# Per-column scratch for the multiply-reduce dot products in a raw Bass candidate-attention kernel

A Trainium2 kernel in raw Bass, reviewed for correctness before it was run.

## The reference

~~~python
import numpy as np
import jax
import jax.numpy as jnp
def _softmax(x, axis=-1):
    return jax.nn.softmax(x, axis=axis)
def _gelu(x):
    return jax.nn.gelu(x, approximate=True)
def _silu(x):
    return jax.nn.silu(x)
def _sigmoid(x):
    return jax.nn.sigmoid(x)
def _layernorm(x, axis=-1, eps=1e-05):
    m = jnp.mean(x, axis=axis, keepdims=True)
    v = jnp.var(x, axis=axis, keepdims=True)
    return (x - m) / jnp.sqrt(v + eps)
def _scatter_add(tgt, idx, src, axis=0):
    return tgt.at[idx].add(src)
def _segment_sum(src, seg, n):
    return jax.ops.segment_sum(src, seg, n)
kernel_name = 'mk_rec_standalone_d1_rec_r8_511369'
def setup_inputs(seed: int=0):
    np.random.seed(seed)
    _w = jnp.asarray
    def _rec_inputs():
        import jax
        import jax.numpy as jnp
        _rk = jax.random.key(seed)
        r_candidate_news_vector = -0.000392918 + 0.999932 * jax.random.normal(jax.random.fold_in(_rk, 1), (512, 64, 256), jnp.float32)
        r_clicked_news_vector = 2.81802e-05 + 1.00001 * jax.random.normal(jax.random.fold_in(_rk, 2), (512, 64, 256), jnp.float32)
        r_mask_cand = jax.random.bernoulli(jax.random.fold_in(_rk, 3), 0.5074, (512, 64))
        r_mask_hist = jax.random.bernoulli(jax.random.fold_in(_rk, 4), 0.5117, (512, 64))
        return (r_candidate_news_vector, r_clicked_news_vector, r_mask_cand, r_mask_hist)
    r_candidate_news_vector, r_clicked_news_vector, r_mask_cand, r_mask_hist = _rec_inputs()
    def _L0_rec_setup():
        import jax, jax.numpy as jnp
        import numpy as np
        B, C, H, D, HID = (1024, 64, 64, 256, 256)
        key = jax.random.key(seed)
        k1, k2, k3, k4, k5, k6, k7, k8 = jax.random.split(key, 8)
        candidate_news_vector = jax.random.normal(k1, (B, C, D), dtype=jnp.float32)
        clicked_news_vector = jax.random.normal(k2, (B, H, D), dtype=jnp.float32)
        mask_cand = jax.random.randint(k3, (B, C), 0, 2).astype(bool).at[:, 0].set(True)
        mask_hist = jax.random.randint(k4, (B, H), 0, 2).astype(bool).at[:, 0].set(True)
        s1 = 1.0 / np.sqrt(2 * D)
        s2 = 1.0 / np.sqrt(HID)
        W1 = jax.random.uniform(k5, (HID, 2 * D), minval=-s1, maxval=s1, dtype=jnp.float32)
        b1 = jax.random.uniform(k6, (HID,), minval=-s1, maxval=s1, dtype=jnp.float32)
        W2 = jax.random.uniform(k7, (1, HID), minval=-s2, maxval=s2, dtype=jnp.float32)
        b2 = jax.random.uniform(k8, (1,), minval=-s2, maxval=s2, dtype=jnp.float32)
        return {'candidate_news_vector': candidate_news_vector, 'clicked_news_vector': clicked_news_vector, 'mask_cand': mask_cand, 'mask_hist': mask_hist, 'W1': W1, 'b1': b1, 'W2': W2, 'b2': b2}
    _L0_rec_all = _L0_rec_setup()
    _L0_rec_in = {k: v for k, v in _L0_rec_all.items() if k in ('W1', 'b1', 'W2', 'b2')}
    del _L0_rec_all
    return {'r_candidate_news_vector': r_candidate_news_vector, 'r_clicked_news_vector': r_clicked_news_vector, 'r_mask_cand': r_mask_cand, 'r_mask_hist': r_mask_hist, 'L0_rec_W1': _L0_rec_in['W1'], 'L0_rec_b1': _L0_rec_in['b1'], 'L0_rec_W2': _L0_rec_in['W2'], 'L0_rec_b2': _L0_rec_in['b2']}
def reference(r_candidate_news_vector, r_clicked_news_vector, r_mask_cand, r_mask_hist, L0_rec_W1, L0_rec_b1, L0_rec_W2, L0_rec_b2):
    import jax
    import jax.numpy as jnp
    def _L0_rec_ref(candidate_news_vector, clicked_news_vector, mask_cand, mask_hist, W1, b1, W2, b2):
        import jax, jax.numpy as jnp
        import numpy as np
        B, C, H, D, HID = (1024, 64, 64, 256, 256)
        d = candidate_news_vector.shape[-1]
        w2 = W2[0]
        v_c = W1[:, :d].T @ w2
        v_h = W1[:, d:].T @ w2
        bias = jnp.dot(w2, b1) + b2[0]
        scores = jnp.einsum('bcd,d->bc', candidate_news_vector, v_c)[:, :, None] + jnp.einsum('bhd,d->bh', clicked_news_vector, v_h)[:, None, :] + bias
        neg = jnp.finfo(scores.dtype).min
        scores = jnp.where(mask_hist[:, None, :], scores, neg)
        weights = jax.nn.softmax(scores, axis=-1)
        weights = jnp.where(mask_cand[:, :, None], weights, 0.0)
        user_vector = jnp.einsum('bch,bhd->bcd', weights, clicked_news_vector)
        return user_vector
    y = _L0_rec_ref(r_candidate_news_vector, r_clicked_news_vector, r_mask_cand, r_mask_hist, L0_rec_W1, L0_rec_b1, L0_rec_W2, L0_rec_b2)
    return y
_drawn_inputs = setup_inputs
def setup_inputs(seed=0):
    import zlib
    import numpy as np
    out = dict(_drawn_inputs(seed))
    spreads = {}
    factors = {}
    for name, (base, spread) in spreads.items():
        noise = np.random.default_rng([zlib.crc32(name.encode()), seed]).standard_normal(out[name].shape)
        drawn = base * np.exp(spread * noise) if base else spread * noise
        out[name] = jnp.asarray(drawn.astype(out[name].dtype))
    for name, factor in factors.items():
        out[name] = (out[name] * factor).astype(out[name].dtype)
    return out
~~~

## The kernel before

This version failed with a data race:

~~~text
RaceCondition: Single-core race (core 0)
WRITE(product) without proper synchronization with prior op WRITE(product) which is DVE instruction #10, but this WRITE is only synchronized with DVE instructions through #9.
Prior Instruction I-192 : DVE TENSOR_TENSOR_REDUCE wait:S[clicked_in0]>=16 out=[dt.float32@product_set:[[256, 128], [1, 256]], dt.float32@s_h0_set:[[8, 128], [1, 1]]] in=[dt.float32@clicked0_set:[[2048, 128], [1, 256]], dt.float32@v_sb_set+256:[[512, 128], [1, 256]], 0, 1] isa_opcode=174 verify=True op_name=TENSOR_TENSOR_REDUCE rd1_en=True subdim=0 shape=CustomDveShape.TTSS imm2=0.0 row=1 perf_max=0 stateful=False 
Current Instruction I-193 : DVE TENSOR_TENSOR_REDUCE out=[dt.float32@product_set:[[256, 128], [1, 256]], dt.float32@s_h0_set+1:[[8, 128], [1, 1]]] in=[dt.float32@clicked0_set+256:[[2048, 128], [1, 256]], dt.float32@v_sb_set+256:[[512, 128], [1, 256]], 0, 1] isa_opcode=174 verify=True op_name=TENSOR_TENSOR_REDUCE rd1_en=True subdim=0 shape=CustomDveShape.TTSS imm2=0.0 row=1 perf_max=0 stateful=False 
~~~

~~~python
from contextlib import ExitStack
import concourse.bass as bass
from concourse import mybir
ALU = mybir.AluOpType
ACT = mybir.ActivationFunctionType
F32 = mybir.dt.float32
U8 = mybir.dt.uint8
AX_X = mybir.AxisListType.X
P = 128
PAIRS = 8
UNROLL = 4
CAP = 2.0 ** 126
def candidate_attention_kernel(
    nc: bass.Bass,
    cand: bass.AP,
    clicked: bass.AP,
    mask_cand: bass.AP,
    mask_hist: bass.AP,
    w1: bass.AP,
    b1: bass.AP,
    w2: bass.AP,
    b2: bass.AP,
    identity: bass.AP,
    same_parity: bass.AP,
    place_candidate: bass.AP,
    place_batch: bass.AP,
    out: bass.AP,
):
    B, C, D = cand.shape
    H = clicked.shape[1]
    HID = w1.shape[0]
    KT = HID // P
    NPAIR = B // 2
    CHUNKS = NPAIR // PAIRS
    ROUNDS = CHUNKS // UNROLL
    EIGHTH = 2 * C * PAIRS // P
    MT = NPAIR // P
    BANKS = PAIRS // 2
    assert 2 * H == P and 2 * C == P and 2 * D == 512 and PAIRS * C == 512
    clicked_v = clicked.rearrange("(k i b) h d -> k (b h) i d", i=PAIRS, b=2)
    out_v = out.rearrange("(k i b) c d -> k (b c) i d", i=PAIRS, b=2)
    cand_v = cand.rearrange("(k n) (q j) d -> k (n q) (j d)", n=2 * PAIRS, j=EIGHTH)
    with ExitStack() as ctx:
        def sb(name, shape, dt=F32):
            return ctx.enter_context(nc.sbuf_tensor(name, shape, dt))
        def ps(name):
            return ctx.enter_context(nc.psum_tensor(name, [P, 512], F32))
        def sem(name):
            return ctx.enter_context(nc.semaphore(name))
        clicked_sb = [sb(f"clicked{u}", [P, PAIRS, D]) for u in range(UNROLL)]
        cand_sb = [sb(f"cand{u}", [P, EIGHTH, D]) for u in range(UNROLL)]
        out_sb = [sb(f"out{u}", [P, PAIRS, D]) for u in range(UNROLL)]
        ident = sb("ident", [P, P])
        parity = sb("parity", [P, P])
        neg_place_c = sb("neg_place_c", [P, PAIRS, 8])
        place_b = sb("place_b", [PAIRS, PAIRS, 2, 8])
        ones_row = sb("ones_row", [1, P])
        ones_col = sb("ones_col", [P, 1])
        w1_sb = sb("w1_sb", [P, KT, 2 * D])
        w2_sb = sb("w2_sb", [P, KT])
        w2_wide = sb("w2_wide", [P, KT, P])
        b1_sb = sb("b1_sb", [P, KT])
        b2_sb = sb("b2_sb", [1, 1])
        v_sb = sb("v_sb", [P, 2 * D])
        bias_sb = sb("bias_sb", [P, 1])
        hist_u8 = sb("hist_u8", [P, MT, P], U8)
        keep_u8 = sb("keep_u8", [P, MT, P], U8)
        hist_f = sb("hist_f", [P, MT, P])
        keep_f = sb("keep_f", [P, MT, P])
        cap = sb("cap", [P, NPAIR])
        keep = sb("keep", [P, NPAIR])
        product = sb("product", [P, D])
        s_h = [sb(f"s_h{u}", [P, PAIRS]) for u in range(2)]
        s_hm = [sb(f"s_hm{u}", [P, PAIRS]) for u in range(2)]
        s_c = [sb(f"s_c{u}", [P, EIGHTH]) for u in range(2)]
        top = [sb(f"top{u}", [PAIRS, 2]) for u in range(2)]
        top_placed = [sb(f"top_placed{u}", [PAIRS, PAIRS, 2, 8]) for u in range(2)]
        top_c = [sb(f"top_c{u}", [P, 1]) for u in range(2)]
        shift = [sb(f"shift{u}", [P, EIGHTH]) for u in range(2)]
        shift_placed = [sb(f"shift_placed{u}", [P, PAIRS, 8, EIGHTH]) for u in range(2)]
        weights = [sb(f"weights{u}", [P, PAIRS, P]) for u in range(2)]
        inv_sum = [sb(f"inv_sum{u}", [P, PAIRS]) for u in range(2)]
        scale = [sb(f"scale{u}", [P, PAIRS]) for u in range(2)]
        user_ps = [ps(f"user_ps{n}") for n in range(BANKS)]
        exponent_ps = ps("exponent_ps")
        turned_ps = ps("turned_ps")
        top_ps = ps("top_ps")
        sum_ps = ps("sum_ps")
        clicked_in = [sem(f"clicked_in{u}") for u in range(UNROLL)]
        cand_in = [sem(f"cand_in{u}") for u in range(UNROLL)]
        stored = [sem(f"stored{u}") for u in range(UNROLL)]
        weights_in = sem("weights_in")
        consts_in = sem("consts_in")
        masks_in = sem("masks_in")
        zeroed = sem("zeroed")
        w2_ready = sem("w2_ready")
        v_ready = sem("v_ready")
        v_copied = sem("v_copied")
        masks_cast = sem("masks_cast")
        masks_turned = sem("masks_turned")
        masks_ready = sem("masks_ready")
        h_dots = sem("h_dots")
        c_dots = sem("c_dots")
        h_masked = sem("h_masked")
        h_turned = sem("h_turned")
        top_found = sem("top_found")
        top_spread = sem("top_spread")
        top_ready = sem("top_ready")
        top_copied = sem("top_copied")
        shifted = sem("shifted")
        placed = sem("placed")
        exponents = sem("exponents")
        exp_done = sem("exp_done")
        sums_ready = sem("sums_ready")
        inverted = sem("inverted")
        scale_ready = sem("scale_ready")
        users_ready = sem("users_ready")
        users_taken = sem("users_taken")
        block = ctx.enter_context(nc.Block())
        @block.sync
        def _(sp):
            sp.dma_start(w2_sb[:], w2.rearrange("a (p t) -> (a p) t", t=KT)).then_inc(weights_in, 16)
            sp.dma_start(w1_sb[:], w1.rearrange("(p t) n -> p t n", t=KT)).then_inc(weights_in, 16)
            sp.dma_start(b1_sb[:], b1.rearrange("(p t) -> p t", t=KT)).then_inc(weights_in, 16)
            sp.dma_start(b2_sb[:], b2.rearrange("(a n) -> a n", a=1)).then_inc(weights_in, 16)
            def load(k, u, again):
                if again:
                    sp.wait_ge(users_ready, BANKS * (k - UNROLL + 1))
                sp.dma_start(clicked_sb[u][:], clicked_v[k]).then_inc(clicked_in[u], 16)
                if again:
                    sp.wait_ge(c_dots, k - UNROLL + 1)
                sp.dma_start(cand_sb[u][:], cand_v[k]).then_inc(cand_in[u], 16)
            def store(k, u):
                sp.wait_ge(users_taken, BANKS * (k + 1))
                sp.dma_start(out_v[k], out_sb[u][:]).then_inc(stored[u], 16)
            load(0, 0, False)
            sp.dma_start(ident[:], identity).then_inc(consts_in, 16)
            sp.dma_start(parity[:], same_parity).then_inc(consts_in, 16)
            sp.dma_start(neg_place_c[:], place_candidate).then_inc(consts_in, 16)
            sp.dma_start(place_b[:], place_batch).then_inc(consts_in, 16)
            half = mask_hist.rearrange("(t p b) h -> p t (b h)", p=P, b=2)
            sp.dma_start(hist_u8[:], half).then_inc(masks_in, 16)
            half = mask_cand.rearrange("(t p b) h -> p t (b h)", p=P, b=2)
            sp.dma_start(keep_u8[:], half).then_inc(masks_in, 16)
            for u in range(1, UNROLL):
                load(u, u, False)
            with sp.Fori(0, ROUNDS - 1) as g:
                for u in range(UNROLL):
                    k = g * UNROLL + u
                    load(k + UNROLL, u, True)
                    store(k, u)
            for u in range(UNROLL):
                store(CHUNKS - UNROLL + u, u)
            for u in range(UNROLL):
                sp.wait_ge(stored[u], 16 * ROUNDS)
        @block.gpsimd
        def _(pool):
            for u in range(2):
                nc.gpsimd.memset(weights[u][:], 0.0).then_inc(zeroed, 1)
        @block.vector
        def _(dve):
            nc.vector.memset(ones_row[:], 1.0)
            nc.vector.memset(ones_col[:], 1.0)
            dve.wait_ge(weights_in, 64)
            nc.vector.tensor_copy(w2_wide[:], w2_sb[:].unsqueeze(2).to_broadcast([P, KT, P])).then_inc(w2_ready, 1)
            dve.wait_ge(v_ready, 1)
            nc.vector.tensor_copy(v_sb[:], exponent_ps[:]).then_inc(v_copied, 1)
            nc.vector.tensor_copy(bias_sb[:], top_ps[:, 0:1]).then_inc(v_copied, 1)
            dve.wait_ge(masks_in, 32)
            nc.vector.tensor_copy(hist_f[:], hist_u8[:]).then_inc(masks_cast, 1)
            nc.vector.tensor_copy(keep_f[:], keep_u8[:]).then_inc(masks_cast, 1)
            dve.wait_ge(masks_turned, 2 * MT)
            nc.vector.tensor_scalar(cap[:], user_ps[0][:, 0:NPAIR], 0.5, 2.0 * CAP, ALU.subtract,
                                    ALU.mult).then_inc(masks_ready, 1)
            nc.vector.tensor_copy(keep[:], user_ps[1][:, 0:NPAIR]).then_inc(masks_ready, 1)
            dve.wait_ge(v_copied, 2)
            dve.wait_ge(masks_ready, 2)
            def dot(data, j, v0, total, u, init):
                return nc.vector.tensor_tensor_reduce(
                    out=product[:], in0=data[:, j, :], in1=v_sb[:, v0:v0 + D], scale=1.0, scalar=init,
                    op0=ALU.mult, op1=ALU.add, accum_out=total[u][:, j:j + 1])
            def clicked_dots(k, u, lo, hi):
                if lo == 0:
                    dve.wait_ge(clicked_in[u], 16 * (k // UNROLL + 1) if isinstance(k, int) else rnd(k, u))
                for j in range(lo, hi):
                    last = dot(clicked_sb[u], j, D, s_h, u % 2, 0.0)
                if hi == PAIRS:
                    last.then_inc(h_dots, 1)
            def rnd(k, u):
                return (k - u) * (16 // UNROLL) + 16
            def masked(k, u):
                dve.wait_ge(h_dots, k + 1)
                nc.vector.tensor_tensor(s_hm[u % 2][:], s_h[u % 2][:], cap[:, bass.ds(k * PAIRS, PAIRS)],
                                        ALU.min).then_inc(h_masked, 1)
            def cand_dots(k, u, lo, hi):
                if lo == 0:
                    dve.wait_ge(cand_in[u], rnd(k, u))
                for j in range(lo, hi):
                    last = dot(cand_sb[u], j, 0, s_c, u % 2, bias_sb[:, 0:1])
                if hi == EIGHTH:
                    last.then_inc(c_dots, 1)
            def batch_top(k, u):
                dve.wait_ge(h_turned, k + 1)
                nc.vector.tensor_reduce(top[u % 2][:], turned_ps[0:PAIRS, 0:P].rearrange("i (b h) -> i b h", b=2),
                                        AX_X, ALU.max).then_inc(top_found, 1)
                dve.wait_ge(top_found, k + 1)
                nc.vector.tensor_tensor(
                    top_placed[u % 2][:].rearrange("k i b q -> k i (b q)").rearrange("k i (b q) -> k i b q", b=2),
                    place_b[:], top[u % 2][:].unsqueeze(1).unsqueeze(3).to_broadcast([PAIRS, PAIRS, 2, 8]),
                    ALU.mult).then_inc(top_spread, 1)
            def candidate_shift(k, u):
                dve.wait_ge(top_ready, k + 1)
                nc.vector.tensor_copy(top_c[u % 2][:], top_ps[:, 0:1]).then_inc(top_copied, 1)
                dve.wait_ge(top_copied, k + 1)
                dve.wait_ge(c_dots, k + 1)
                nc.vector.scalar_tensor_tensor(out=shift[u % 2][:], in0=s_c[u % 2][:], scalar=top_c[u % 2][:, 0:1],
                                               in1=s_c[u % 2][:], op0=ALU.add, op1=ALU.subtract).then_inc(shifted, 1)
                dve.wait_ge(shifted, k + 1)
                nc.vector.tensor_tensor(
                    shift_placed[u % 2][:],
                    neg_place_c[:].unsqueeze(3).to_broadcast([P, PAIRS, 8, EIGHTH]),
                    shift[u % 2][:].unsqueeze(1).unsqueeze(1).to_broadcast([P, PAIRS, 8, EIGHTH]),
                    ALU.mult).then_inc(placed, 1)
            def row_scale(k, u):
                dve.wait_ge(sums_ready, k + 1)
                nc.vector.reciprocal(inv_sum[u % 2][:], sum_ps[:, 0:PAIRS]).then_inc(inverted, 1)
                dve.wait_ge(inverted, k + 1)
                nc.vector.tensor_tensor(scale[u % 2][:], inv_sum[u % 2][:], keep[:, bass.ds(k * PAIRS, PAIRS)],
                                        ALU.mult).then_inc(scale_ready, 1)
            def step(k, u, behind1, behind2):
                clicked_dots(k, u, 0, 4)
                if behind2:
                    row_scale(k - 2, u - 2)
                clicked_dots(k, u, 4, PAIRS)
                masked(k, u)
                if behind1:
                    candidate_shift(k - 1, u - 1)
                cand_dots(k, u, 0, 4)
                batch_top(k, u)
                cand_dots(k, u, 4, EIGHTH)
            dve.wait_ge(consts_in, 64)
            for u in range(UNROLL):
                step(u, u, u >= 1, u >= 2)
            with dve.Fori(1, ROUNDS) as g:
                for u in range(UNROLL):
                    step(g * UNROLL + u, u, True, True)
            row_scale(CHUNKS - 2, 0)
            candidate_shift(CHUNKS - 1, 1)
            row_scale(CHUNKS - 1, 1)
        @block.tensor
        def _(pe):
            pe.wait_ge(w2_ready, 1)
            for t in range(KT):
                nc.tensor.matmul(exponent_ps[:], w2_wide[:, t, :], w1_sb[:, t, :], start=(t == 0), stop=(t == KT - 1))
            for t in range(KT):
                nc.tensor.matmul(top_ps[:, 0:1], w2_wide[:, t, :], b1_sb[:, t:t + 1], start=(t == 0), stop=False)
            nc.tensor.matmul(top_ps[:, 0:1], ones_row[:], b2_sb[:], start=False, stop=True).then_inc(v_ready, 1)
            pe.wait_ge(consts_in, 64)
            pe.wait_ge(masks_cast, 2)
            for n, flat in enumerate((hist_f, keep_f)):
                for t in range(MT):
                    nc.tensor.transpose(user_ps[n][:, t * P:(t + 1) * P], flat[:, t, :], ident[:]).then_inc(masks_turned, 1)
            pe.wait_ge(masks_ready, 2)
            def turn_scores(k, u):
                pe.wait_ge(h_masked, k + 1)
                nc.tensor.transpose(turned_ps[0:PAIRS, 0:P], s_hm[u % 2][:], ident[:]).then_inc(h_turned, 1)
            def spread_top(k, u):
                pe.wait_ge(top_spread, k + 1)
                nc.tensor.matmul(top_ps[:, 0:1], top_placed[u % 2][:].rearrange("k i b q -> k (i b q)"),
                                 ones_col[0:PAIRS, :], start=True, stop=True).then_inc(top_ready, 1)
            def spread_exponents(k, u, again):
                pe.wait_ge(placed, k + 1)
                if again:
                    pe.wait_ge(exp_done, k)
                nc.tensor.matmul(exponent_ps[:], parity[:], shift_placed[u % 2][:].rearrange("p i q j -> p (i q j)"),
                                 start=True, stop=False)
                nc.tensor.matmul(exponent_ps[:], ident[:], s_hm[u % 2][:].unsqueeze(2).to_broadcast([P, PAIRS, C]),
                                 start=False, stop=True).then_inc(exponents, 1)
            def products(k, u, again):
                pe.wait_ge(exp_done, k + 1)
                if again:
                    pe.wait_ge(inverted, k)
                for i in range(PAIRS):
                    last = nc.tensor.matmul(sum_ps[:, i:i + 1], weights[u % 2][:, i, :], ones_col[:], start=True, stop=True)
                last.then_inc(sums_ready, 1)
                for n in range(BANKS):
                    if again:
                        pe.wait_ge(users_taken, BANKS * (k - 1) + n + 1)
                    for i in (2 * n, 2 * n + 1):
                        last = nc.tensor.matmul(user_ps[n][:, (i % 2) * D:(i % 2 + 1) * D], weights[u % 2][:, i, :],
                                                clicked_sb[u][:, i, :], start=True, stop=True)
                    last.then_inc(users_ready, 1)
            def step(k, u, behind1, behind2):
                turn_scores(k, u)
                if behind1:
                    spread_exponents(k - 1, u - 1, behind2)
                spread_top(k, u)
                if behind1:
                    products(k - 1, (u - 1) % UNROLL, behind2)
            for u in range(UNROLL):
                step(u, u, u >= 1, u >= 2)
            with pe.Fori(1, ROUNDS) as g:
                for u in range(UNROLL):
                    step(g * UNROLL + u, u, True, True)
            spread_exponents(CHUNKS - 1, UNROLL - 1, True)
            products(CHUNKS - 1, UNROLL - 1, True)
        @block.scalar
        def _(act):
            def exponentials(k, u):
                act.wait_ge(exponents, k + 1)
                e = exponent_ps[:].rearrange("p (i c) -> p i c", c=C)
                nc.scalar.activation(weights[u % 2][0:H, :, 0:C], e[0:H], ACT.Exp)
                nc.scalar.activation(weights[u % 2][H:P, :, C:2 * C], e[H:P], ACT.Exp).then_inc(exp_done, 1)
            def take_users(k, u, again):
                act.wait_ge(scale_ready, k + 1)
                if again is not None:
                    act.wait_ge(stored[u], again)
                for n in range(BANKS):
                    act.wait_ge(users_ready, BANKS * k + n + 1)
                    for i in (2 * n, 2 * n + 1):
                        last = nc.scalar.activation(out_sb[u][:, i, :], user_ps[n][:, (i % 2) * D:(i % 2 + 1) * D],
                                                    ACT.Copy, scale=scale[u % 2][:, i:i + 1])
                    last.then_inc(users_taken, 1)
            act.wait_ge(zeroed, 2)
            for u in range(UNROLL):
                exponentials(u, u)
                if u >= 1:
                    take_users(u - 1, u - 1, None)
            with act.Fori(1, ROUNDS) as g:
                for u in range(UNROLL):
                    exponentials(g * UNROLL + u, u)
                    if u == 0:
                        take_users(g * UNROLL - 1, UNROLL - 1, 16 * (g - 1))
                    else:
                        take_users(g * UNROLL + u - 1, u - 1, 16 * g)
            take_users(CHUNKS - 1, UNROLL - 1, 16 * (ROUNDS - 1))
_INS = ["r_candidate_news_vector", "r_clicked_news_vector", "r_mask_cand", "r_mask_hist",
        "L0_rec_W1", "L0_rec_b1", "L0_rec_W2", "L0_rec_b2"]
def _placements():
    import numpy as np
    p = np.arange(P)
    ident = np.eye(P, dtype=np.float32)
    parity = (((p[:, None] // 8) % 2) == (p[None, :] // 64)).astype(np.float32)
    place_c = -((p[:, None, None] // 16 == np.arange(PAIRS)[None, :, None])
                & (p[:, None, None] % 8 == np.arange(8)[None, None, :])).astype(np.float32)
    place_b = np.zeros((PAIRS, PAIRS, 2, 8), np.float32)
    place_b[np.arange(PAIRS), np.arange(PAIRS)] = 1.0
    return {"identity": ident, "same_parity": parity, "place_candidate": place_c, "place_batch": place_b}
def kernel(**inputs):
    import numpy as np
    import concourse.bacc as bacc
    from concourse import mybir as _mybir
    from concourse.bass_utils import run_bass_kernel_spmd
    nc = bacc.Bacc("TRN2", target_bir_lowering=False, num_devices=1)
    arrays, args = {}, []
    for name, a in [(n, inputs[n]) for n in _INS] + list(_placements().items()):
        a = np.ascontiguousarray(a)
        if a.dtype == np.bool_:
            a = a.view(np.uint8)
        arrays[f"in_{name}_dram"] = a
        args.append(nc.dram_tensor(f"in_{name}_dram", a.shape, _mybir.dt.from_np(a.dtype), kind="ExternalInput").ap())
    shape = inputs["r_candidate_news_vector"].shape
    args.append(nc.dram_tensor("out_0_dram", shape, F32, kind="ExternalOutput").ap())
    candidate_attention_kernel(nc, *args)
    r = run_bass_kernel_spmd(nc, [arrays], core_ids=[0])
    return r.results[0]["out_0_dram"]
~~~

## The change

The kernel scores candidates and history with VectorE multiply-reduce dots, forms a masked softmax, and multiplies the weights by the clicked vectors, pipelining 32 chunks over five engines with hand-written semaphores. This change gives every dot its own place for the elementwise product, so consecutive dots need no wait between them. Clicked dots write to one of eight slices of a larger `product`, because the clicked data is still needed by TensorE. Candidate dots overwrite their own input, which nothing reads again, and the clicked wait now uses the same `rnd` formula as the candidate wait.

~~~diff
--- before.py
+++ after.py
@@ -68,9 +68,9 @@
         hist_f = sb("hist_f", [P, MT, P])
         keep_f = sb("keep_f", [P, MT, P])
         cap = sb("cap", [P, NPAIR])
         keep = sb("keep", [P, NPAIR])
-        product = sb("product", [P, D])
+        product = sb("product", [P, PAIRS, D])
         s_h = [sb(f"s_h{u}", [P, PAIRS]) for u in range(2)]
         s_hm = [sb(f"s_hm{u}", [P, PAIRS]) for u in range(2)]
         s_c = [sb(f"s_c{u}", [P, EIGHTH]) for u in range(2)]
         top = [sb(f"top{u}", [PAIRS, 2]) for u in range(2)]
@@ -174,17 +174,17 @@
                                     ALU.mult).then_inc(masks_ready, 1)
             nc.vector.tensor_copy(keep[:], user_ps[1][:, 0:NPAIR]).then_inc(masks_ready, 1)
             dve.wait_ge(v_copied, 2)
             dve.wait_ge(masks_ready, 2)
-            def dot(data, j, v0, total, u, init):
+            def dot(product, data, j, v0, total, u, init):
                 return nc.vector.tensor_tensor_reduce(
-                    out=product[:], in0=data[:, j, :], in1=v_sb[:, v0:v0 + D], scale=1.0, scalar=init,
+                    out=product[:, j, :], in0=data[:, j, :], in1=v_sb[:, v0:v0 + D], scale=1.0, scalar=init,
                     op0=ALU.mult, op1=ALU.add, accum_out=total[u][:, j:j + 1])
             def clicked_dots(k, u, lo, hi):
                 if lo == 0:
-                    dve.wait_ge(clicked_in[u], 16 * (k // UNROLL + 1) if isinstance(k, int) else rnd(k, u))
+                    dve.wait_ge(clicked_in[u], rnd(k, u))
                 for j in range(lo, hi):
-                    last = dot(clicked_sb[u], j, D, s_h, u % 2, 0.0)
+                    last = dot(product, clicked_sb[u], j, D, s_h, u % 2, 0.0)
                 if hi == PAIRS:
                     last.then_inc(h_dots, 1)
             def rnd(k, u):
                 return (k - u) * (16 // UNROLL) + 16
@@ -195,9 +195,9 @@
             def cand_dots(k, u, lo, hi):
                 if lo == 0:
                     dve.wait_ge(cand_in[u], rnd(k, u))
                 for j in range(lo, hi):
-                    last = dot(cand_sb[u], j, 0, s_c, u % 2, bias_sb[:, 0:1])
+                    last = dot(cand_sb[u], cand_sb[u], j, 0, s_c, u % 2, bias_sb[:, 0:1])
                 if hi == EIGHTH:
                     last.then_inc(c_dots, 1)
             def batch_top(k, u):
                 dve.wait_ge(h_turned, k + 1)
~~~

## The check

The check is the build for the chip, then a run in the instruction-level simulator with its race detector on. The run must end, and the outputs must be finite and agree with the reference within bounds. The ways it can end:

A. it passes
B. a data race: two accesses to the same memory (SBUF, PSUM or DRAM) that nothing orders, a PSUM bank conflict among them
C. a semaphore race: a wait that different increments can meet, or an increment or clear that is not ordered with a wait and can change what the wait sees
D. deadlock or hang: instructions wait on each other for ever, whether the build finds the cycle, the simulator stops, or the run times out
E. NaN or inf turns up in an output or on the way
F. wrong values: finite, but they differ from the reference by more than the check allows
G. a read of memory that was never written or still holds another tile's data, or an access out of bounds
H. the build refuses the kernel: no space, an operand or instruction that the hardware rules do not allow, or a check of the builder such as low-precision accumulation
I. the chip stops the program with an error

## The review, before the run

The earlier report shows that the detector does not take two consecutive VectorE writes as ordered without a semaphore. Every same-engine reuse therefore needs checking, as do the cross-engine ones. Sizes: NPAIR 256, CHUNKS 32, ROUNDS 8, EIGHTH 8, MT 2, BANKS 4.

**`product`.** Within a chunk, `product[:, j, :]` is disjoint for j = 0..7. Slice j is written again one chunk later. `masked(k)` has by then executed `dve.wait_ge(h_dots, k + 1)`, which covers all eight dots of chunk k. Safe.

**`cand_sb` in place.** Output and `in0` are the identical access pattern, and the j slices are disjoint. No later code reads the candidates. The reload of chunk k+4 waits for `c_dots` to reach k+1, which the last dot raises, and the next dots wait on `cand_in`. Safe.

**Accumulator columns.**
- `s_h` columns are distinct within a chunk. Buffer u%2 returns at k+2, after `batch_top(k)` waited on `h_turned`, which follows TensorE's wait on `h_masked`. The read in `masked(k)` is therefore ordered.
- `s_c` is read in `candidate_shift(k)`, which then waits on `shifted`. The rewrite at k+2 comes later.

**Other VectorE buffers.**
- `s_hm` is rewritten at step k after `row_scale(k-2)` waited for `sums_ready` ≥ k-1. That count follows both TensorE reads of chunk k-2.
- `shift` and `shift_placed` for chunk k follow `row_scale(k-1)`, hence `products(k-1)`, hence the older exponent matmuls.
- `top` and `top_placed` are covered by the `top_ready` wait.
- `inv_sum` and `scale` for chunk k follow `sums_ready` ≥ k+1. That needs `exp_done` ≥ k+1, and ScalarE runs `take_users(k-2)` before `exponentials(k)`. This is the longest ordering chain, and it holds in the prologue and the loop.

**PSUM, eight banks exactly.**
- `exponent_ps`: `exp_done` ≥ k before chunk k.
- `sum_ps`: `inverted` ≥ k.
- `user_ps[n]`: `users_taken` ≥ 4(k-1)+n+1.
- `turned_ps`: the preceding `spread_top` waited on `top_spread`, after the reduce.
- `top_ps`: `spread_exponents(k-1)` waited on `placed`, after the copy of `top_ps`.
- Groups sharing a bank each close before the next opens; the exponent pair accumulates with start then stop.

**ScalarE, loads and stores.** `weights[u%2]` is rewritten after `take_users(k-2)` saw all its `users_ready` counts. `out_sb[u]` waits for `stored[u]` at 16·g, or 16·(g-1) for buffer 3 at u = 0, which equals the number of earlier uses. Clicked reloads wait for `users_ready` ≥ 4(k+1).

**Counts.** `rnd` gives 16 in the prologue and 16(g+1) in round g, for integer and register k alike. Each slot semaphore has one DMA in flight. `weights_in` 64, `consts_in` 64 and `masks_in` 32 match 4, 4 and 2 DMAs. The final `stored` is 8·16 = 128.

**Deadlock.** VectorE step k needs `sums_ready` k-1 and `top_ready` k, both produced by TensorE step k-1. TensorE step k needs `inverted` k-1, raised early in VectorE step k. SP issues load k+4 before it waits to store k. The tails at chunks 30 and 31 use the right parities. No cycle found.

**Layout and numerics.** Candidate partition (2i+b)·8+q agrees with `top_placed` and with both placement matrices. The two mask transposes give (b h) by pair. Caps are ±2^126, so masked terms exponentiate to zero without inf or NaN. `(s_c + top) - s_c` is the maximum up to rounding, which cancels in the normalisation. The gpsimd memsets fill the off-diagonal halves of `weights`, ordered by `zeroed`.

**Space and build.** `product` grows from 1 to 8 KiB per partition. The total is about 130 KiB, below the roughly 208 KiB usable that the Trainium skill's "SBUF — State Buffer" gives. The earlier version built and ran to the first dots; no operand shape beyond the scratch differs.

Least trust: the in-place `dot(cand_sb[u], cand_sb[u], j, 0, s_c, ...)`, a custom VectorE instruction with a pointer initial value, together with the loop bodies, which the earlier run never reached. Exact-address in-place elementwise work reads each element before writing it, so no fault follows from that.

Chances: A 0.80, B 0.08, C 0.02, D 0.03, E 0.01, F 0.03, G 0.01, H 0.02, I 0.00.

Forecast: A

## The result

The version passed the check.

## Why

The earlier run decides what ordering the detector demands. It stopped on two consecutive dots that both wrote `product`: "this WRITE is only synchronized with DVE instructions through #9". Counting the VectorE code from the top gives two memsets, the `w2_wide` copy, the `v_sb` and `bias_sb` copies, two mask casts, then `cap` and `keep`. That makes nine instructions, so the first dot is #10. The last of the nine raises `masks_ready`, which VectorE then waits for. In the detector's account a wait on a VectorE instruction's increment therefore covers the earlier VectorE instructions too, and program order alone did not order the two dots.

**Clicked dots.** `out=product[:, j, :]` gives j = 0..7 eight disjoint slices, so no two clicked dots of a chunk write the same bytes of `product`. Slice j is written again in the next chunk. Before that, `masked` executes `dve.wait_ge(h_dots, k + 1)`. The increment sits on the j = 7 dot, so the wait covers all eight.

Four slices taken as j modulo 4 would not have been enough. In steps 0 and 1 `behind2` is false, so no VectorE wait stands between dots 0–3 and dots 4–7. That variant was not run.

**Candidate dots.** `dot(cand_sb[u], cand_sb[u], j, 0, s_c, ...)` writes each product over its own input, at the same address pattern, and the slices are disjoint. Nothing reads the candidates afterwards. SP reloads the buffer only after `sp.wait_ge(c_dots, k - UNROLL + 1)`, and the last dot raises that count. The next dots wait on `cand_in[u]`.

Sending these products into the same eight `product` slices would have raced. Candidate dots 4–7 of chunk 0 are followed by clicked dots 4–7 of chunk 1. Step 1 has no `row_scale`, and the only wait in between is `clicked_in[1]`, which a DMA raises. This variant was not run either.

The same in-place trick on `clicked_sb` would have given wrong values. TensorE uses `clicked_sb[u][:, i, :]` as the moving operand in `products`.

**The reworded wait.** `rnd(k, u)` is `(k - u) * 4 + 16`. In the prologue k equals u, which gives 16, the same as `16 * (k // UNROLL + 1)`. The loop already used `rnd`, so no count changed.

**The rest of the pipeline.** The earlier run stopped before any of it, so of the two runs shown this is the first to reach it.
- `scale` for chunk k follows `sums_ready`, hence `exp_done` of chunk k. ScalarE raises that only after `take_users(k-2)` has read the old values.
- `s_hm` is rewritten after `row_scale(k-2)`, which waits until TensorE has finished both reads of chunk k-2.
- From chunk 1 on, each `user_ps` bank waits for `users_taken` of the previous chunk.

The pass covers the kernel as a whole, in the simulator, and does not show which single wait is needed. Some waits may be redundant; no run shown leaves one out. The size of the numerical error is not shown.

## On a chip

Nothing shown ran on a chip. The Trainium skill's "VectorE: DVE Perf Modes" warns that a single-source operation whose output partly overlaps its input can go wrong in 2-port modes, but it does not speak of an exact in-place `tensor_tensor_reduce`, so that dot and the hand-written PSUM ordering remain to be confirmed there.

## The review in hindsight

The forecast was right. The deciding step was the `product` paragraph: the slices are disjoint within a chunk, and "`masked(k)` has by then executed `dve.wait_ge(h_dots, k + 1)`, which covers all eight dots of chunk k". The check of `cand_sb` against its reload through `c_dots` closed the other half of the change.

There are two small gaps. The word "covers" assumes that one increment on the last dot stands for the seven before it. The tool message supports this with "through #9", and the review did not say so.

The review also checked the in-place candidate write for safety without saying what it is for. It did not note that, by the detector's rule, sharing the eight slices of `product` would have raced in the prologue, where step 1 lacks `row_scale`. That is a reason for the two kinds of dot to have separate destinations, unless a wait is added.

## What to carry to other kernels

When a race is fixed by giving each instruction its own scratch slice, find the next write to the same slice and name the wait between the two, including in prologue steps where conditional waits are missing. In raw Bass code, treat two VectorE writes to the same bytes as unordered unless a wait that depends on the completion of the first, or an explicit drain, stands between them; a wait that something unrelated to the first write raises, such as a DMA load, does not count. Here the detector let a wait on a later VectorE instruction's increment cover the earlier ones; do not carry that over to DMAs, which do not complete in issue order. Before reusing an input as scratch, list every instruction, on any engine, that still reads it and the wait that guards its reload.
